# Completion counting for the query-part write-out to DRAM in a cross-attention and mixture-of-experts kernel

A Trainium2 kernel in raw Bass, reviewed for correctness before it was run.

## The reference

~~~python
import numpy as np
import jax
import jax.numpy as jnp
def _softmax(x, axis=-1):
    return jax.nn.softmax(x, axis=axis)
def _gelu(x):
    return jax.nn.gelu(x, approximate=True)
def _silu(x):
    return jax.nn.silu(x)
def _sigmoid(x):
    return jax.nn.sigmoid(x)
def _layernorm(x, axis=-1, eps=1e-05):
    m = jnp.mean(x, axis=axis, keepdims=True)
    v = jnp.var(x, axis=axis, keepdims=True)
    return (x - m) / jnp.sqrt(v + eps)
def _scatter_add(tgt, idx, src, axis=0):
    return tgt.at[idx].add(src)
def _segment_sum(src, seg, n):
    return jax.ops.segment_sum(src, seg, n)
kernel_name = 'mk_xattn_ffn_d1_seqx_r4_97787a'
def setup_inputs(seed: int=0):
    np.random.seed(seed)
    _w = jnp.asarray
    def _rec_inputs():
        import jax
        import jax.numpy as jnp
        _rk = jax.random.key(seed)
        x = 7.22e-05 + 1 * jax.random.normal(jax.random.fold_in(_rk, 1), (8, 256, 256), jnp.float32)
        _lenS = 256 - jax.random.randint(jax.random.fold_in(_rk, 7), (8,), 0, max(1, 256 // 4) + 1, jnp.int32)
        _lenS2 = 77 - jax.random.randint(jax.random.fold_in(_rk, 8), (8,), 0, max(1, 77 // 4) + 1, jnp.int32)
        _ctx_768P = jax.random.normal(jax.random.fold_in(_rk, 11), (8, 16, 192), jnp.float32)
        _ctx_768c = jax.random.dirichlet(jax.random.fold_in(_rk, 511), 0.3 * jnp.ones((16,), jnp.float32), (8, 77))
        _ctx_768t = jnp.einsum('bsk,bkd->bsd', _ctx_768c, _ctx_768P)
        _ctx_768t = _ctx_768t * jax.lax.rsqrt(jnp.mean(jnp.square(_ctx_768t)) + 1e-12) * 0.953939
        ctx_768 = -0.000191848 + 0.999787 * (_ctx_768t + 0.3 * jax.random.normal(jax.random.fold_in(_rk, 611), (8, 77, 192), jnp.float32))
        return (x, ctx_768)
    x, ctx_768 = _rec_inputs()
    def _L0_xattn_setup():
        import math
        import jax, jax.numpy as jnp
        import numpy as np
        B, SQ, SKV = (4, 512, 512)
        D_EMBED, D_CROSS, D_ATT, N_HEADS = (256, 192, 256, 16)
        D_HEAD = D_ATT // N_HEADS
        def _split_heads(t):
            b, s, _ = t.shape
            return t.reshape(b, s, N_HEADS, D_HEAD).transpose(0, 2, 1, 3)
        key = jax.random.key(seed)
        ks = jax.random.split(key, 10)
        s_e = 1.0 / math.sqrt(D_EMBED)
        s_c = 1.0 / math.sqrt(D_CROSS)
        s_a = 1.0 / math.sqrt(D_ATT)
        return {'x': jax.random.normal(ks[0], (B, SQ, D_EMBED), jnp.float32), 'y': jax.random.normal(ks[1], (B, SKV, D_CROSS), jnp.float32), 'Wq': jax.random.normal(ks[2], (D_EMBED, D_ATT), jnp.float32) * s_e, 'bq': jax.random.normal(ks[3], (D_ATT,), jnp.float32) * 0.01, 'Wk': jax.random.normal(ks[4], (D_CROSS, D_ATT), jnp.float32) * s_c, 'bk': jax.random.normal(ks[5], (D_ATT,), jnp.float32) * 0.01, 'Wv': jax.random.normal(ks[6], (D_CROSS, D_ATT), jnp.float32) * s_c, 'bv': jax.random.normal(ks[7], (D_ATT,), jnp.float32) * 0.01, 'Wo': jax.random.normal(ks[8], (D_ATT, D_EMBED), jnp.float32) * s_a, 'bo': jax.random.normal(ks[9], (D_EMBED,), jnp.float32) * 0.01}
    _L0_xattn_all = _L0_xattn_setup()
    _L0_xattn_in = {k: v for k, v in _L0_xattn_all.items() if k in ('Wq', 'bq', 'Wk', 'bk', 'Wv', 'bv', 'Wo', 'bo')}
    del _L0_xattn_all
    def _L0_ffn_setup():
        import jax, jax.numpy as jnp
        import numpy as np
        B, S, H, E = (4, 512, 256, 8)
        key = jax.random.key(seed)
        k1, k2, k3 = jax.random.split(key, 3)
        scale_w = 1.0 / np.sqrt(H)
        return {'x': jax.random.normal(k1, (B, S, H), dtype=jnp.float32), 'router_w': jax.random.normal(k2, (H, E), dtype=jnp.float32) * scale_w, 'router_b': jnp.zeros((E,), dtype=jnp.float32), 'expert_w': jax.random.normal(k3, (E, H, H), dtype=jnp.float32) * scale_w, 'expert_b': jnp.zeros((E, H), dtype=jnp.float32)}
    _L0_ffn_all = _L0_ffn_setup()
    _L0_ffn_in = {k: v for k, v in _L0_ffn_all.items() if k in ('router_w', 'router_b', 'expert_w', 'expert_b')}
    del _L0_ffn_all
    return {'x': x, 'ctx_768': ctx_768, 'L0_xattn_Wq': _L0_xattn_in['Wq'], 'L0_xattn_bq': _L0_xattn_in['bq'], 'L0_xattn_Wk': _L0_xattn_in['Wk'], 'L0_xattn_bk': _L0_xattn_in['bk'], 'L0_xattn_Wv': _L0_xattn_in['Wv'], 'L0_xattn_bv': _L0_xattn_in['bv'], 'L0_xattn_Wo': _L0_xattn_in['Wo'], 'L0_xattn_bo': _L0_xattn_in['bo'], 'L0_ffn_router_w': _L0_ffn_in['router_w'], 'L0_ffn_router_b': _L0_ffn_in['router_b'], 'L0_ffn_expert_w': _L0_ffn_in['expert_w'], 'L0_ffn_expert_b': _L0_ffn_in['expert_b']}
def reference(x, ctx_768, L0_xattn_Wq, L0_xattn_bq, L0_xattn_Wk, L0_xattn_bk, L0_xattn_Wv, L0_xattn_bv, L0_xattn_Wo, L0_xattn_bo, L0_ffn_router_w, L0_ffn_router_b, L0_ffn_expert_w, L0_ffn_expert_b):
    import jax
    import jax.numpy as jnp
    def _L0_xattn_ref(x, y, Wq, bq, Wk, bk, Wv, bv, Wo, bo):
        import math
        import jax, jax.numpy as jnp
        import numpy as np
        B, SQ, SKV = (4, 512, 512)
        D_EMBED, D_CROSS, D_ATT, N_HEADS = (256, 192, 256, 16)
        D_HEAD = D_ATT // N_HEADS
        def _split_heads(t):
            b, s, _ = t.shape
            return t.reshape(b, s, N_HEADS, D_HEAD).transpose(0, 2, 1, 3)
        q = _split_heads(x @ Wq + bq)
        k = _split_heads(y @ Wk + bk)
        v = _split_heads(y @ Wv + bv)
        scale = 1.0 / math.sqrt(D_HEAD)
        scores = jnp.einsum('bhqd,bhkd->bhqk', q, k) * scale
        weights = jax.nn.softmax(scores, axis=-1)
        out = jnp.einsum('bhqk,bhkd->bhqd', weights, v)
        out = out.transpose(0, 2, 1, 3).reshape(x.shape[0], x.shape[1], D_ATT)
        return out @ Wo + bo
    def _L0_ffn_ref(x, router_w, router_b, expert_w, expert_b):
        import jax, jax.numpy as jnp
        import numpy as np
        B, S, H, E = (4, 512, 256, 8)
        b, s, h = x.shape
        xt = x.reshape(b * s, h)
        logits = xt @ router_w + router_b
        probs = jax.nn.softmax(logits, axis=-1)
        gate = jnp.max(probs, axis=-1)
        idx = jnp.argmax(probs, axis=-1)
        out_all = jnp.einsum('th,ehd->ted', xt, expert_w) + expert_b[None, :, :]
        e_out = jnp.take_along_axis(out_all, idx[:, None, None], axis=1)[:, 0, :]
        y = gate[:, None] * e_out
        return y.reshape(b, s, h)
    x = x + _L0_xattn_ref(_layernorm(x, axis=-1), ctx_768, L0_xattn_Wq, L0_xattn_bq, L0_xattn_Wk, L0_xattn_bk, L0_xattn_Wv, L0_xattn_bv, L0_xattn_Wo, L0_xattn_bo)
    x = x + _L0_ffn_ref(_layernorm(x, axis=-1), L0_ffn_router_w, L0_ffn_router_b, L0_ffn_expert_w, L0_ffn_expert_b)
    return x
_drawn_inputs = setup_inputs
def setup_inputs(seed=0):
    import zlib
    import numpy as np
    out = dict(_drawn_inputs(seed))
    spreads = {'L0_ffn_router_b': (0.0, 0.1), 'L0_ffn_expert_b': (0.0, 0.1)}
    factors = {'L0_xattn_bq': 7.229, 'L0_xattn_bk': 8.0, 'L0_xattn_bv': 2.707}
    for name, (base, spread) in spreads.items():
        noise = np.random.default_rng([zlib.crc32(name.encode()), seed]).standard_normal(out[name].shape)
        drawn = base * np.exp(spread * noise) if base else spread * noise
        out[name] = jnp.asarray(drawn.astype(out[name].dtype))
    for name, factor in factors.items():
        out[name] = (out[name] * factor).astype(out[name].dtype)
    return out
~~~

## The kernel before

This version failed with a semaphore race:

~~~text
SemaphoreRace: SP (I-75) waits for semaphore $133 s_qwr >= 16, which can be met by SP (I-71) (incremented it to 16) and also by SP (I-73) (incremented it to 32): on hardware the wait may pass after either.
~~~

~~~python
from contextlib import ExitStack
import concourse.bass as bass
from concourse import mybir
ALU = mybir.AluOpType
ACT = mybir.ActivationFunctionType
F32 = mybir.dt.float32
BF16 = mybir.dt.bfloat16
AX_X = mybir.AxisListType.X
P = 128
def xattn_moe_kernel(nc, x, ctx_in, wq, bq, wk, bk, wv, bv, wo, bo, router_w, router_b, expert_w, expert_b, out):
    B, SQ, DM = x.shape
    _, SK, DC = ctx_in.shape
    NE = router_w.shape[1]
    HEADS = 16
    DH = DM // HEADS
    C = DM // P
    HC = P // DH
    T = SQ // P
    NT = B * T
    CC = 2
    DCC = DC // CC
    HB = B // 2
    EPS = 1e-5
    QBLK, KBLK = (0, 0, 0, 1, 1, 2), (0, 1, 2, 0, 1, 0)
    NBLK = len(QBLK)
    QRING = 3
    SCALE = DH ** -0.5
    assert DM == 256 and SQ == 256 and T == 2 and C == 2 and B % 2 == 0
    x_v = x.rearrange("b (p i) d -> b p i d", i=T)
    out_v = out.rearrange("b (p i) d -> b p i d", i=T)
    q_dram = nc.dram_tensor("q_parts", (B, 3, DM, SQ), BF16, kind="Internal").ap()
    k_dram = nc.dram_tensor("k_parts", (3, DM, B * SK), BF16, kind="Internal").ap()
    with ExitStack() as ctx:
        def sb(name, shape, dt=F32):
            return ctx.enter_context(nc.sbuf_tensor(name, shape, dt))
        def sem(name):
            return ctx.enter_context(nc.semaphore(name))
        bank = [ctx.enter_context(nc.psum_tensor(f"bank{i}", [P, 512], F32)) for i in range(2)]
        s_ps = ctx.enter_context(nc.psum_tensor("s_ps", [P, 4, 512], F32))
        pv_ps = [ctx.enter_context(nc.psum_tensor(f"pv{i}", [P, 512], F32)) for i in range(2)]
        ident = sb("ident", [P, P])
        identb = sb("identb", [P, P], BF16)
        sel = sb("sel", [P, HEADS, SK], BF16)
        onespair = sb("onespair", [P, 2, 32])
        iota_e = sb("iota_e", [P, NE])
        eps_half = sb("eps_half", [P, 2])
        wq_sb = sb("wq_sb", [P, C, DM])
        wk_sb = sb("wk_sb", [DCC, CC, DM])
        wv_sb = sb("wv_sb", [DCC, CC, DM])
        wo_sb = sb("wo_sb", [P, C, DM])
        wr_sb = sb("wr_sb", [P, C, NE])
        we_sb = sb("we_sb", [P, C, NE, DM])
        bq_sb = sb("bq_sb", [P, C])
        bq_s = sb("bq_s", [P, C])
        bk_sb = sb("bk_sb", [P, C])
        bv_sb = sb("bv_sb", [SK, DM])
        bo_sb = sb("bo_sb", [P, DM])
        br_sb = sb("br_sb", [P, NE])
        be_sb = sb("be_sb", [P, NE, DM])
        ctx_sb = sb("ctx_sb", [SK, B, DC])
        ctxT = sb("ctxT", [DCC, CC, B * SK])
        kT = sb("kT", [P, C, B * SK])
        kr = sb("kr", [P, C, B * SK])
        kpart = sb("kpart", [P, 3, C, B * SK], BF16)
        kst = sb("kst", [NBLK * DH, HEADS, B * SK], BF16)
        q32 = sb("q32", [P, 2, C, SQ])
        qr = sb("qr", [P, 2, C, SQ])
        qpart = sb("qpart", [P, 2, 3, C, SQ], BF16)
        qst = sb("qst", [NBLK * DH, QRING, HEADS, SQ], BF16)
        vpad = sb("vpad", [P, B, HEADS, 32])
        x_sb = sb("x_sb", [P, B, T, DM])
        stats = sb("stats", [P, B, T, 6])
        mv = sb("mv", [P, B, T, 2])
        rstd = sb("rstd", [P, B, T])
        xn = sb("xn", [P, 2, T, DM])
        xnT = sb("xnT", [P, 2, C, SQ])
        smax = sb("smax", [P, 2, T, HEADS])
        nmax = sb("nmax", [P, 2, T, 2 * HEADS], BF16)
        nmaxT = sb("nmaxT", [P, 2, SQ], BF16)
        probs = sb("probs", [P, 4, 4, SQ])
        rden = sb("rden", [P, 2, SQ])
        attnT = sb("attnT", [P, 2, C, SQ])
        stats2 = sb("stats2", [P, B, T, 6])
        mv2 = sb("mv2", [P, B, T, 2])
        rstd2 = sb("rstd2", [P, B, T])
        xn2T = sb("xn2T", [P, C, B * SQ])
        lg = sb("lg", [P, NT, NE])
        lgm = sb("lgm", [P, NT, NE])
        elg = sb("elg", [P, NT, NE])
        lmx = sb("lmx", [P, NT])
        idx = sb("idx", [P, NT])
        cand = sb("cand", [P, NT, NE])
        gate = sb("gate", [P, NT])
        ohg = sb("ohg", [P, NT, NE])
        names = ("ones ident_z const wk wv wq bkq bv ctx wo bo router we be sem_bqs "
                 "ctxT ctxT_sb kT kT_sb kh kr km kl kwr krd xT xT_sb q q_sb qh qr qm ql qwr v v_sb vpad_z probs_z nmaxT_z "
                 "bn mv rstd xn xbo "
                 "mx smax nmh nml nmT nmT_sb st exp pv rdenp attn wo_ps x2 bn2 mv2 rstd2 xn2 x2T x2T_sb "
                 "lg_ps lg rt elg ffn acc ymine out").split()
        S = {n: sem("s_" + n) for n in names}
        s_qrd = [sem(f"s_qrd{i}") for i in range(QRING)]
        s_x = [sem(f"s_xload{b}") for b in range(B)]
        def jobs_of(b):
            mx = [("mx", b + 1, k) for k in range(T * HEADS // 4)] + [("nm", b + 1, 0)] if b + 1 < B else []
            done = b >= 1
            groups = [mx[0:3], mx[3:6] + [("wo", b - 1, 0)] * done, mx[6:8] + [("x2T", b - 1, 0)] * done,
                      mx[8:9] + [("lg", b - 1, 0)] * done]
            return groups
        sched = [[("mx", 0, k) for k in range(T * HEADS // 4)] + [("nm", 0, 0)]]
        for b in range(B):
            sched += jobs_of(b)
        sched.append([("wo", B - 1, 0), ("x2T", B - 1, 0), ("lg", B - 1, 0)])
        def freed_by(job):
            kind, b, k = job
            return {"mx": (S["smax"], 8 * b + k + 1), "nm": (S["nmT_sb"], b + 1), "wo": (S["x2"], b + 1),
                    "x2T": (S["x2T_sb"], b + 1), "lg": (S["lg"], b + 1)}[kind]
        flat = [j for g in sched for j in g]
        slot_of = {j: n % 2 for n, j in enumerate(flat)}
        before = {j: (flat[n - 2] if n >= 2 else None) for n, j in enumerate(flat)}
        block = ctx.enter_context(nc.Block())
        @block.sync
        def _(sp):
            for b in range(B):
                sp.dma_start(x_sb[:, b, :, :], x_v[b]).then_inc(s_x[b], 16)
                if b == 0:
                    sp.dma_start(wq_sb[:], wq.rearrange("(c p) n -> p c n", p=P)).then_inc(S["wq"], 16)
            sp.wait_ge(S["kl"], 2 * 1)
            sp.dma_start(k_dram.rearrange("t (c p) k -> p t c k", p=P), kpart[:]).then_inc(S["kwr"], 16)
            sp.wait_ge(S["kwr"], 16)
            for i, part in enumerate(KBLK):
                sp.dma_start(kst[i * DH:(i + 1) * DH], k_dram[part].rearrange("(h d) k -> d h k", d=DH)).then_inc(S["krd"], 16)
            def query_out(b):
                sp.wait_ge(S["ql"], b + 1)
                sp.dma_start(q_dram[b].rearrange("t (c p) s -> p t c s", p=P), qpart[:, b % 2]).then_inc(S["qwr"], 16)
            def query_rows(b):
                if b >= QRING:
                    sp.wait_ge(S["st"], 4 * (b - QRING + 1))
                sp.wait_ge(S["qwr"], 16 * (b + 1))
                for i, part in enumerate(QBLK):
                    sp.dma_start(qst[i * DH:(i + 1) * DH, b % QRING],
                                 q_dram[b, part].rearrange("(h d) s -> d h s", d=DH)).then_inc(s_qrd[b % QRING], 16)
            for b in range(B):
                query_out(b)
                if 1 <= b <= QRING:
                    query_rows(b - 1)
            sp.dma_start(wo_sb[:], wo.rearrange("(c p) n -> p c n", p=P)).then_inc(S["wo"], 16)
            sp.dma_start(bo_sb[:], bo.unsqueeze(0).broadcast_to([P, DM])).then_inc(S["bo"], 16)
            sp.dma_start(wr_sb[:], router_w.rearrange("(c p) n -> p c n", p=P)).then_inc(S["router"], 16)
            sp.dma_start(br_sb[:], router_b.unsqueeze(0).broadcast_to([P, NE])).then_inc(S["router"], 16)
            for c in range(C):
                sp.dma_start(we_sb[:, c], expert_w[:, c * P:(c + 1) * P, :].rearrange("e p n -> p e n")).then_inc(S["we"], 16)
            sp.dma_start(be_sb[:].rearrange("p e n -> p (e n)"),
                         expert_b.rearrange("e n -> (e n)").unsqueeze(0).broadcast_to([P, NE * DM])).then_inc(S["be"], 16)
            for b in range(QRING, B):
                query_rows(b)
            for t in range(NT):
                sp.wait_ge(S["acc"], (2 * NE + 0) * (t + 1))
                if t % T == T - 1:
                    sp.dma_start(out_v[t // T], x_sb[:, t // T, :, :]).then_inc(S["out"], 16)
            sp.wait_ge(S["out"], 16 * B)
        @block.gpsimd
        def _(pool):
            g = nc.gpsimd
            g.memset(ident[:], 0.0).then_inc(S["ident_z"], 1)
            g.memset(identb[:], 0.0).then_inc(S["ident_z"], 1)
            g.memset(sel[:], 0.0).then_inc(S["ident_z"], 1)
            g.memset(onespair[:], 0.0).then_inc(S["ident_z"], 1)
            g.memset(eps_half[:], -0.5).then_inc(S["ident_z"], 1)
            g.iota(iota_e[:], pattern=[[1, NE]], base=0, channel_multiplier=0,
                   allow_small_or_imprecise_dtypes=True).then_inc(S["ident_z"], 1)
            pool.wait_ge(S["ident_z"], 6)
            for m in (ident, identb):
                g.affine_select(out=m[:], in_=m[:], compare_op=ALU.not_equal, fill=1.0, base=0,
                                pattern=[[-1, P]], channel_multiplier=1).then_inc(S["const"], 1)
            for par in range(2):
                g.memset(onespair[:, par, 16 * par:16 * par + 16], 1.0).then_inc(S["const"], 1)
            g.memset(vpad[:], 0.0).then_inc(S["vpad_z"], 1)
            for half in range(2):
                if half:
                    pool.wait_ge(S["const"], 5)
                g.affine_select(out=sel[:], in_=sel[:], compare_op=ALU.not_equal, fill=1.0, base=-HEADS * half,
                                pattern=[[-1, HEADS], [0, SK]], channel_multiplier=1).then_inc(S["const"], 1)
            g.memset(nmaxT[:], 0.0).then_inc(S["nmaxT_z"], 1)
            def inv_std(b, mv_, rstd_, ready, done):
                pool.wait_ge(S[ready], b + 1)
                g.tensor_tensor(rstd_[:, b, :], mv_[:, b, :, 1], eps_half[:, 0:T], ALU.pow).then_inc(S[done], 1)
            pool.wait_ge(S["const"], 6)
            def query_low(b):
                pool.wait_ge(S["qm"], b + 1)
                g.tensor_tensor(qpart[:, b % 2, 2], qr[:, b % 2], qpart[:, b % 2, 1], ALU.subtract).then_inc(S["ql"], 1)
            for b in range(B):
                inv_std(b, mv, rstd, "mv", "rstd")
                if b >= 1:
                    query_low(b - 1)
            query_low(B - 1)
            for b in range(B):
                pool.wait_ge(S["xn"], T * (b + 1))
                if b == 0:
                    pool.wait_ge(S["bo"], 16)
                g.tensor_tensor(x_sb[:, b], x_sb[:, b], bo_sb[:].unsqueeze(1).broadcast_to([P, T, DM]),
                                ALU.add).then_inc(S["xbo"], 1)
            for b in range(B):
                inv_std(b, mv2, rstd2, "mv2", "rstd2")
        @block.scalar
        def _(act):
            a = nc.scalar
            act.dma_start(ctx_sb[:], ctx_in.rearrange("b s d -> s b d")).then_inc(S["ctx"], 16)
            act.dma_start(wk_sb[:], wk.rearrange("(c p) n -> p c n", p=DCC)).then_inc(S["wk"], 16)
            act.dma_start(bk_sb[:], bk.rearrange("(c p) -> p c", p=P), allow_slow_non_contiguous=True).then_inc(S["bkq"], 16)
            act.dma_start(bq_sb[:], bq.rearrange("(c p) -> p c", p=P), allow_slow_non_contiguous=True).then_inc(S["bkq"], 16)
            act.dma_start(wv_sb[:], wv.rearrange("(c p) n -> p c n", p=DCC)).then_inc(S["wv"], 16)
            act.dma_start(bv_sb[:], bv.unsqueeze(0).broadcast_to([SK, DM])).then_inc(S["bv"], 16)
            act.wait_ge(S["bkq"], 32)
            a.mul(bq_s[:], bq_sb[:], SCALE).then_inc(S["sem_bqs"], 1)
            act.wait_ge(S["sem_bqs"], 1)
            for n in range(4):
                c, half = n // 2, n % 2
                act.wait_ge(S["ctxT"], n + 1)
                a.copy(ctxT[:, c, half * HB * SK:(half + 1) * HB * SK],
                       s_ps[0:DCC, n, 0:HB * SK]).then_inc(S["ctxT_sb"], 1)
            kbanks = [bank[0], bank[1], pv_ps[0], pv_ps[1]]
            for n in range(4):
                half, m = n // 2, n % 2
                act.wait_ge(S["kT"], n + 1)
                a.activation(kT[:, m, half * HB * SK:(half + 1) * HB * SK], kbanks[n][:, 0:HB * SK], ACT.Identity,
                             bias=bk_sb[:, m:m + 1]).then_inc(S["kT_sb"], 1)
            act.wait_ge(S["kT_sb"], 4)
            a.copy(kpart[:, 0], kT[:]).then_inc(S["kh"], 1)
            for b in range(B):
                act.wait_ge(S["xT"], b + 1)
                if b >= 2:
                    act.wait_ge(S["q"], b - 1)
                a.copy(xnT[:, b % 2].rearrange("p c s -> p (c s)"), bank[b % 2][:]).then_inc(S["xT_sb"], 1)
                act.wait_ge(S["q"], b + 1)
                for m in range(C):
                    if b >= 2:
                        act.wait_ge(S["qr"], b - 1)
                    a.activation(q32[:, b % 2, m], s_ps[:, b % 2, m * SQ:(m + 1) * SQ], ACT.Identity,
                                 bias=bq_s[:, m:m + 1], scale=SCALE).then_inc(S["q_sb"], 1)
                act.wait_ge(S["q_sb"], 2 * (b + 1))
                if b >= 2:
                    act.wait_ge(S["qwr"], 16 * (b - 1))
                a.copy(qpart[:, b % 2, 0], q32[:, b % 2]).then_inc(S["qh"], 1)
            def copy_nmaxT(b):
                act.wait_ge(S["nmT"], b + 1)
                if b == 0:
                    act.wait_ge(S["nmaxT_z"], 1)
                if b >= 2:
                    act.wait_ge(S["st"], 4 * (b - 1))
                src = bank[slot_of[("nm", b, 0)]][0:2 * HEADS, 0:P].bitcast(BF16)
                a.copy(nmaxT[0:2 * HEADS, b % 2, :], src).then_inc(S["nmT_sb"], 1)
            def copy_x2T(b):
                act.wait_ge(S["x2T"], b + 1)
                a.copy(xn2T[:, :, b * SQ:(b + 1) * SQ],
                       bank[slot_of[("x2T", b, 0)]][:].rearrange("p (c s) -> p c s", c=C)).then_inc(S["x2T_sb"], 1)
            copy_nmaxT(0)
            act.wait_ge(S["probs_z"], 1)
            for b in range(B):
                for q in range(4):
                    n = 4 * b + q
                    act.wait_ge(S["st"], n + 1)
                    if n >= 4:
                        act.wait_ge(S["pv"], (n - 4) // 2 + 1)
                    a.activation(probs[0:SK, n % 4].rearrange("p (a j) s -> p a (j s)", a=2),
                                 s_ps[0:SK, 2 * (n % 2):2 * (n % 2) + 2, :], ACT.Exp).then_inc(S["exp"], 1)
                    if q == 2 and b >= 1:
                        copy_x2T(b - 1)
                if b + 1 < B:
                    copy_nmaxT(b + 1)
            copy_x2T(B - 1)
            act.wait_ge(S["rt"], 2)
            a.activation(elg[:], lgm[:], ACT.Exp).then_inc(S["elg"], 1)
        @block.vector
        def _(dve):
            v = nc.vector
            def layer_norm(b, src, stats_, mv_, rstd_, names_, first):
                bn_, mv_n, rstd_n, xn_n = names_
                for i in range(T):
                    v.bn_stats(stats_[:, b, i, :], src[:, b, i, :]).then_inc(S[bn_], 1)
                for i in range(T):
                    dve.wait_ge(S[bn_], T * b + i + 1)
                    last = v.bn_aggr(mv_[:, b, i, :], stats_[:, b, i, :])
                    last.then_inc(S[bn_ + "a"], 1)
                dve.wait_ge(S[bn_ + "a"], T * (b + 1))
                v.tensor_scalar(mv_[:, b, :, 1], mv_[:, b, :, 1], EPS, None, ALU.add).then_inc(S[mv_n], 1)
            def normalise(b, src, mv_, rstd_, rstd_n, xn_n):
                dve.wait_ge(S[rstd_n], b + 1)
                for i in range(T):
                    v.tensor_scalar(xn[:, b % 2, i, :], src[:, b, i, :], mv_[:, b, i, 0:1], rstd_[:, b, i:i + 1],
                                    ALU.subtract, ALU.mult).then_inc(S[xn_n], 1)
            v.memset(probs[64:P], 0.0).then_inc(S["probs_z"], 1)
            S["bna"], S["bn2a"] = sem("s_bna"), sem("s_bn2a")
            def key_parts():
                dve.wait_ge(S["kh"], 1)
                v.tensor_tensor(kr[:], kT[:], kpart[:, 0], ALU.subtract).then_inc(S["kr"], 1)
                dve.wait_ge(S["kr"], 1)
                v.tensor_copy(kpart[:, 1], kr[:]).then_inc(S["km"], 1)
                dve.wait_ge(S["km"], 1)
                v.tensor_tensor(kpart[:, 2], kr[:], kpart[:, 1], ALU.subtract).then_inc(S["kl"], 2)
            def query_parts(b):
                dve.wait_ge(S["qh"], b + 1)
                if b >= 2:
                    dve.wait_ge(S["ql"], b - 1)
                v.tensor_tensor(qr[:, b % 2], q32[:, b % 2], qpart[:, b % 2, 0], ALU.subtract).then_inc(S["qr"], 1)
                dve.wait_ge(S["qr"], b + 1)
                v.tensor_copy(qpart[:, b % 2, 1], qr[:, b % 2]).then_inc(S["qm"], 1)
            for b in range(B + 2):
                if b == 1:
                    key_parts()
                if b >= 2:
                    query_parts(b - 2)
                if b < B:
                    dve.wait_ge(s_x[b], 16)
                    layer_norm(b, x_sb, stats, mv, rstd, ("bn", "mv", "rstd", "xn"), True)
                if b == 1:
                    dve.wait_ge(S["vpad_z"], 1)
                    dve.wait_ge(S["bv"], 16)
                if b < B:
                    if b >= 2:
                        dve.wait_ge(S["xT"], b - 1)
                    normalise(b, x_sb, mv, rstd, "rstd", "xn")
                if 1 <= b <= B:
                    n = b - 1
                    dve.wait_ge(S["v"], n + 1)
                    for par in range(2):
                        v.tensor_tensor(
                            vpad[0:SK, n].rearrange("p (j r) e -> p j r e", r=2)[:, :, par, 16 * par:16 * par + 16],
                            s_ps[0:SK, 2 + n % 2, 0:DM].rearrange("p (j r e) -> p j r e", r=2, e=DH)[:, :, par, :],
                            bv_sb[:].rearrange("p (j r e) -> p j r e", r=2, e=DH)[:, :, par, :],
                            ALU.add).then_inc(S["v_sb"], 1)
            def max_jobs(b, ks):
                for k in ks:
                    i, grp = k // 4, k % 4
                    dve.wait_ge(S["mx"], 8 * b + k + 1)
                    if b >= 2 and k == 0:
                        dve.wait_ge(S["nml"], b - 1)
                    v.tensor_reduce(smax[:, b % 2, i, 4 * grp:4 * grp + 4],
                                    bank[slot_of[("mx", b, k)]][:, 0:4 * SK].rearrange("p (h k) -> p h k", k=SK),
                                    AX_X, ALU.max).then_inc(S["smax"], 1)
            def neg_max(b):
                dve.wait_ge(S["smax"], 8 * (b + 1))
                if b >= 2:
                    dve.wait_ge(S["nmT"], b - 1)
                v.tensor_scalar(nmax[:, b % 2, :, 0:HEADS], smax[:, b % 2], -1.0, None, ALU.mult).then_inc(S["nmh"], 1)
                dve.wait_ge(S["nmh"], b + 1)
                v.scalar_tensor_tensor(out=nmax[:, b % 2, :, HEADS:2 * HEADS], in0=smax[:, b % 2], scalar=-1.0,
                                       in1=nmax[:, b % 2, :, 0:HEADS], op0=ALU.mult, op1=ALU.subtract).then_inc(S["nml"], 1)
            def divide(b, c):
                n = 2 * b + c
                dve.wait_ge(S["pv"], n + 1)
                if n >= 1:
                    dve.wait_ge(S["attn"], n)
                v.reciprocal(rden[:, c], pv_ps[c][:, SQ:2 * SQ]).then_inc(S["rdenp"], 1)
                dve.wait_ge(S["rdenp"], n + 1)
                if b >= 2:
                    dve.wait_ge(S["wo_ps"], b - 1)
                v.tensor_tensor(attnT[:, b % 2, c], pv_ps[c][:, 0:SQ], rden[:, c], ALU.mult).then_inc(S["attn"], 1)
            def residual(b):
                dve.wait_ge(S["wo_ps"], b + 1)
                dve.wait_ge(S["xbo"], b + 1)
                v.tensor_tensor(x_sb[:, b], bank[slot_of[("wo", b, 0)]][:].rearrange("p (i d) -> p i d", i=T),
                                x_sb[:, b], ALU.add).then_inc(S["x2"], 1)
                dve.wait_ge(S["x2"], b + 1)
                layer_norm(b, x_sb, stats2, mv2, rstd2, ("bn2", "mv2", "rstd2", "xn2"), False)
            def norm2(b):
                if b >= 2:
                    dve.wait_ge(S["x2T"], b - 1)
                normalise(b, x_sb, mv2, rstd2, "rstd2", "xn2")
            def logits(b):
                dve.wait_ge(S["lg_ps"], b + 1)
                v.tensor_tensor(lg[:, T * b:T * b + T],
                                bank[slot_of[("lg", b, 0)]][:, 0:T * NE].rearrange("p (i e) -> p i e", i=T),
                                br_sb[:].unsqueeze(1).broadcast_to([P, T, NE]), ALU.add).then_inc(S["lg"], 1)
            max_jobs(0, range(8))
            neg_max(0)
            dve.wait_ge(S["router"], 32)
            for b in range(B):
                if b >= 1:
                    divide(b - 1, 1)
                if b + 1 < B:
                    max_jobs(b + 1, range(0, 6))
                if b >= 1:
                    residual(b - 1)
                if b + 1 < B:
                    max_jobs(b + 1, range(6, 8))
                    neg_max(b + 1)
                if b >= 1:
                    norm2(b - 1)
                divide(b, 0)
                if b >= 1:
                    logits(b - 1)
            divide(B - 1, 1)
            residual(B - 1)
            norm2(B - 1)
            logits(B - 1)
            dve.wait_ge(S["lg"], B)
            v.tensor_reduce(lmx[:], lg[:], AX_X, ALU.max).then_inc(S["rt"], 1)
            dve.wait_ge(S["rt"], 1)
            v.tensor_tensor(lgm[:], lg[:], lmx[:].unsqueeze(2).broadcast_to([P, NT, NE]), ALU.subtract).then_inc(S["rt"], 1)
            dve.wait_ge(S["rt"], 2)
            v.tensor_scalar(cand[:], lgm[:], 0.0, float(NE), ALU.is_lt, ALU.mult).then_inc(S["rt"], 1)
            dve.wait_ge(S["rt"], 3)
            v.tensor_tensor(cand[:], cand[:], iota_e[:].unsqueeze(1).broadcast_to([P, NT, NE]), ALU.add).then_inc(S["rt"], 1)
            dve.wait_ge(S["rt"], 4)
            v.tensor_reduce(idx[:], cand[:], AX_X, ALU.min).then_inc(S["rt"], 1)
            dve.wait_ge(S["rt"], 5)
            v.tensor_tensor(ohg[:], cand[:], idx[:].unsqueeze(2).broadcast_to([P, NT, NE]), ALU.is_equal).then_inc(S["rt"], 1)
            dve.wait_ge(S["elg"], 1)
            v.tensor_reduce(gate[:], elg[:], AX_X, ALU.add).then_inc(S["rt"], 1)
            dve.wait_ge(S["rt"], 7)
            v.reciprocal(gate[:], gate[:]).then_inc(S["rt"], 1)
            dve.wait_ge(S["rt"], 8)
            v.tensor_tensor(ohg[:], ohg[:], gate[:].unsqueeze(2).broadcast_to([P, NT, NE]), ALU.mult).then_inc(S["rt"], 1)
            dve.wait_ge(S["rt"], 9)
            dve.wait_ge(S["be"], 16)
            n = 0
            for t in range(NT):
                y = x_sb[:, t // T, t % T, :]
                for e in range(NE):
                    if n:
                        dve.wait_ge(S["acc"], n)
                    v.scalar_tensor_tensor(out=y, in0=be_sb[:, e, :], scalar=ohg[:, t, e:e + 1], in1=y,
                                           op0=ALU.mult, op1=ALU.add).then_inc(S["acc"], 1)
                    n += 1
                    g = (NE // 2) * t + e // 2
                    dve.wait_ge(S["ffn"], g + 1)
                    dve.wait_ge(S["acc"], n)
                    v.scalar_tensor_tensor(out=y, in0=s_ps[:, g % 4, (e % 2) * DM:(e % 2 + 1) * DM],
                                           scalar=ohg[:, t, e:e + 1], in1=y,
                                           op0=ALU.mult, op1=ALU.add).then_inc(S["acc"], 1)
                    n += 1
        @block.tensor
        def _(pe):
            m_ = nc.tensor.matmul
            pe.wait_ge(S["const"], 2)
            pe.wait_ge(S["ctx"], 16)
            for n in range(4):
                c, half = n // 2, n % 2
                for b in range(HB):
                    last = nc.tensor.transpose(s_ps[0:DCC, n, b * SK:(b + 1) * SK],
                                               ctx_sb[:, half * HB + b, c * DCC:(c + 1) * DCC], ident[0:SK, 0:SK])
                last.then_inc(S["ctxT"], 1)
            kbanks = [bank[0], bank[1], pv_ps[0], pv_ps[1]]
            pe.wait_ge(S["wk"], 16)
            for n in range(4):
                half, m = n // 2, n % 2
                pe.wait_ge(S["ctxT_sb"], half + 3)
                for c in range(CC):
                    last = m_(kbanks[n][:, 0:HB * SK], wk_sb[:, c, m * P:(m + 1) * P],
                              ctxT[:, c, half * HB * SK:(half + 1) * HB * SK], start=(c == 0), stop=(c == CC - 1))
                last.then_inc(S["kT"], 1)
            pe.wait_ge(S["wv"], 16)
            pe.wait_ge(S["wq"], 16)
            pe.wait_ge(S["ctxT_sb"], 4)
            def values(b):
                if b >= 2:
                    pe.wait_ge(S["v_sb"], 2 * (b - 1))
                for c in range(CC):
                    last = m_(s_ps[0:SK, 2 + b % 2, 0:DM], ctxT[:, c, b * SK:(b + 1) * SK], wv_sb[:, c, :],
                              start=(c == 0), stop=(c == CC - 1))
                last.then_inc(S["v"], 1)
            def x_transposes(b):
                pe.wait_ge(S["xn"], T * (b + 1))
                if b >= 2:
                    pe.wait_ge(S["xT_sb"], b - 1)
                else:
                    pe.wait_ge(S["kT_sb"], b + 1)
                for c in range(C):
                    for i in range(T):
                        last = nc.tensor.transpose(bank[b % 2][:, c * SQ + i * P:c * SQ + (i + 1) * P],
                                                   xn[:, b % 2, i, c * P:(c + 1) * P], ident[:])
                last.then_inc(S["xT"], 1)
            def queries(b):
                pe.wait_ge(S["xT_sb"], b + 1)
                if b >= 2:
                    pe.wait_ge(S["q_sb"], 2 * (b - 1))
                for m in range(C):
                    for c in range(C):
                        last = m_(s_ps[:, b % 2, m * SQ:(m + 1) * SQ], wq_sb[:, c, m * P:(m + 1) * P],
                                  xnT[:, b % 2, c, :], start=(c == 0), stop=(c == C - 1))
                last.then_inc(S["q"], 1)
            for b in range(B):
                x_transposes(b)
                values(b)
                queries(b)
            def job(j):
                kind, b, k = j
                dst = bank[slot_of[j]]
                if before[j] is not None:
                    pe.wait_ge(*freed_by(before[j]))
                if kind == "mx":
                    i, grp = k // 4, k % 4
                    c, h0 = grp // 2, 4 * (grp % 2)
                    pe.wait_ge(s_qrd[b % QRING], 16 * NBLK * (b // QRING + 1))
                    for j in range(4):
                        last = m_(dst[:, j * SK:(j + 1) * SK], qst[:, b % QRING, HC * c + h0 + j, i * P:(i + 1) * P],
                                  kst[:, HC * c + h0 + j, b * SK:(b + 1) * SK], start=True, stop=True)
                    last.then_inc(S["mx"], 1)
                elif kind == "nm":
                    pe.wait_ge(S["nml"], b + 1)
                    d = dst[0:2 * HEADS, 0:P].bitcast(BF16)
                    for i in range(T):
                        last = nc.tensor.transpose(d[:, i * P:(i + 1) * P], nmax[:, b % 2, i, :], identb[:])
                    last.then_inc(S["nmT"], 1)
                elif kind == "wo":
                    pe.wait_ge(S["attn"], 2 * (b + 1))
                    for i in range(T):
                        for c in range(C):
                            last = m_(dst[:, i * DM:(i + 1) * DM], attnT[:, b % 2, c, i * P:(i + 1) * P], wo_sb[:, c, :],
                                      start=(c == 0), stop=(c == C - 1))
                    last.then_inc(S["wo_ps"], 1)
                elif kind == "x2T":
                    pe.wait_ge(S["xn2"], T * (b + 1))
                    for c in range(C):
                        for i in range(T):
                            last = nc.tensor.transpose(dst[:, c * SQ + i * P:c * SQ + (i + 1) * P],
                                                       xn[:, b % 2, i, c * P:(c + 1) * P], ident[:])
                    last.then_inc(S["x2T"], 1)
                else:
                    pe.wait_ge(S["x2T_sb"], b + 1)
                    for i in range(T):
                        for c in range(C):
                            last = m_(dst[:, i * NE:(i + 1) * NE], xn2T[:, c, b * SQ + i * P:b * SQ + (i + 1) * P],
                                      wr_sb[:, c, :], start=(c == 0), stop=(c == C - 1))
                    last.then_inc(S["lg_ps"], 1)
            def scores(n):
                b, c, par = n // 4, n % 4 // 2, n % 2
                if n >= 2:
                    pe.wait_ge(S["exp"], n - 1)
                for j in range(4):
                    hl = 2 * j + par
                    dst = s_ps[0:SK, 2 * (n % 2) + j // 2, (j % 2) * SQ:(j % 2 + 1) * SQ]
                    m_(dst, kst[:, HC * c + hl, b * SK:(b + 1) * SK], qst[:, b % QRING, HC * c + hl, :],
                       start=True, stop=False)
                    last = m_(dst, sel[:, HC * c + hl, :], nmaxT[:, b % 2, :], start=False, stop=True)
                last.then_inc(S["st"], 1)
            def weighted(n):
                b, c, par = n // 4, n % 4 // 2, n % 2
                pe.wait_ge(S["exp"], n + 1)
                if par == 0 and b >= 1:
                    pe.wait_ge(S["attn"], 2 * (b - 1) + c + 1)
                for j in range(4):
                    m_(pv_ps[c][32 * j:32 * j + 32, 0:SQ], vpad[:, b, HC * c + 2 * j + par, :], probs[:, n % 4, j, :],
                       start=(par == 0), stop=(par == 1))
                if par == 1:
                    for r in range(2):
                        for j in range(4):
                            last = m_(pv_ps[c][32 * j:32 * j + 32, SQ:2 * SQ], onespair[:, r, :],
                                      probs[:, (n - 1 + r) % 4, j, :], start=(r == 0), stop=(r == 1))
                    last.then_inc(S["pv"], 1)
            pe.wait_ge(S["q_sb"], 2 * B)
            pe.wait_ge(S["v_sb"], 2 * B)
            pe.wait_ge(S["krd"], 16 * NBLK)
            pe.wait_ge(S["const"], 6)
            for j in sched[0]:
                job(j)
            pe.wait_ge(S["wo"], 16)
            pe.wait_ge(S["router"], 32)
            for n in range(4 * B):
                b = n // 4
                if n % 4 == 0:
                    pe.wait_ge(S["nmT_sb"], b + 1)
                scores(n)
                if n >= 1:
                    weighted(n - 1)
                for j in sched[1 + n]:
                    job(j)
            weighted(4 * B - 1)
            for j in sched[-1]:
                job(j)
            pe.wait_ge(S["we"], 16 * C)
            pe.wait_ge(S["exp"], 4 * B)
            for t in range(NT):
                for e2 in range(NE // 2):
                    g = (NE // 2) * t + e2
                    if g >= 4:
                        pe.wait_ge(S["acc"], 4 * (g - 4) + 4)
                    for c in range(C):
                        last = m_(s_ps[:, g % 4, :], xn2T[:, c, t * P:(t + 1) * P],
                                  we_sb[:, c, 2 * e2:2 * e2 + 2, :].rearrange("p e n -> p (e n)"),
                                  start=(c == 0), stop=(c == C - 1))
                    last.then_inc(S["ffn"], 1)
_INS = ['x', 'ctx_768', 'L0_xattn_Wq', 'L0_xattn_bq', 'L0_xattn_Wk', 'L0_xattn_bk', 'L0_xattn_Wv', 'L0_xattn_bv',
        'L0_xattn_Wo', 'L0_xattn_bo', 'L0_ffn_router_w', 'L0_ffn_router_b', 'L0_ffn_expert_w', 'L0_ffn_expert_b']
_OUTS = [((8, 256, 256), 'float32')]
def kernel(**inputs):
    import numpy as _np
    import concourse.bacc as _bacc
    from concourse import mybir as _mybir
    from concourse.bass_utils import run_bass_kernel_spmd as _run
    nc = _bacc.Bacc("TRN2", target_bir_lowering=False, num_devices=1)
    arrays, args = {}, []
    for name in _INS:
        a = _np.ascontiguousarray(inputs[name])
        arrays[f"in_{name}_dram"] = a
        args.append(nc.dram_tensor(f"in_{name}_dram", a.shape, _mybir.dt.from_np(a.dtype), kind="ExternalInput").ap())
    for i, (shape, dtype) in enumerate(_OUTS):
        dt = _mybir.dt.from_np(_np.dtype(dtype))
        args.append(nc.dram_tensor(f"out_{i}_dram", shape, dt, kind="ExternalOutput").ap())
    xattn_moe_kernel(nc, *args)
    r = _run(nc, [arrays], core_ids=[0])
    got = tuple(r.results[0][f"out_{i}_dram"] for i in range(len(_OUTS)))
    return got[0]
~~~

## The change

The kernel splits queries and keys into three bf16 parts, writes them to DRAM, and reads them back stacked on 96 partitions so that one bf16 matmul gives a near-fp32 score. The query parts go out through a two-slot buffer, `qpart[:, b % 2]`. The change gives each slot its own completion semaphore, `s_qwr[b % 2]`, and recomputes the thresholds of the DRAM read-back on SP and of the slot reuse on ACT. Write-outs of neighbouring batches may then stay in flight together without sharing a count.

~~~diff
--- before.py
+++ after.py
@@ -92,13 +92,14 @@
         cand = sb("cand", [P, NT, NE])
         gate = sb("gate", [P, NT])
         ohg = sb("ohg", [P, NT, NE])
         names = ("ones ident_z const wk wv wq bkq bv ctx wo bo router we be sem_bqs "
-                 "ctxT ctxT_sb kT kT_sb kh kr km kl kwr krd xT xT_sb q q_sb qh qr qm ql qwr v v_sb vpad_z probs_z nmaxT_z "
+                 "ctxT ctxT_sb kT kT_sb kh kr km kl kwr krd xT xT_sb q q_sb qh qr qm ql v v_sb vpad_z probs_z nmaxT_z "
                  "bn mv rstd xn xbo "
                  "mx smax nmh nml nmT nmT_sb st exp pv rdenp attn wo_ps x2 bn2 mv2 rstd2 xn2 x2T x2T_sb "
                  "lg_ps lg rt elg ffn acc ymine out").split()
         S = {n: sem("s_" + n) for n in names}
+        s_qwr = [sem(f"s_qwr{i}") for i in range(2)]
         s_qrd = [sem(f"s_qrd{i}") for i in range(QRING)]
         s_x = [sem(f"s_xload{b}") for b in range(B)]
         def jobs_of(b):
             mx = [("mx", b + 1, k) for k in range(T * HEADS // 4)] + [("nm", b + 1, 0)] if b + 1 < B else []
@@ -130,13 +131,13 @@
             for i, part in enumerate(KBLK):
                 sp.dma_start(kst[i * DH:(i + 1) * DH], k_dram[part].rearrange("(h d) k -> d h k", d=DH)).then_inc(S["krd"], 16)
             def query_out(b):
                 sp.wait_ge(S["ql"], b + 1)
-                sp.dma_start(q_dram[b].rearrange("t (c p) s -> p t c s", p=P), qpart[:, b % 2]).then_inc(S["qwr"], 16)
+                sp.dma_start(q_dram[b].rearrange("t (c p) s -> p t c s", p=P), qpart[:, b % 2]).then_inc(s_qwr[b % 2], 16)
             def query_rows(b):
                 if b >= QRING:
                     sp.wait_ge(S["st"], 4 * (b - QRING + 1))
-                sp.wait_ge(S["qwr"], 16 * (b + 1))
+                sp.wait_ge(s_qwr[b % 2], 16 * (b // 2 + 1))
                 for i, part in enumerate(QBLK):
                     sp.dma_start(qst[i * DH:(i + 1) * DH, b % QRING],
                                  q_dram[b, part].rearrange("(h d) s -> d h s", d=DH)).then_inc(s_qrd[b % QRING], 16)
             for b in range(B):
@@ -238,9 +239,9 @@
                     a.activation(q32[:, b % 2, m], s_ps[:, b % 2, m * SQ:(m + 1) * SQ], ACT.Identity,
                                  bias=bq_s[:, m:m + 1], scale=SCALE).then_inc(S["q_sb"], 1)
                 act.wait_ge(S["q_sb"], 2 * (b + 1))
                 if b >= 2:
-                    act.wait_ge(S["qwr"], 16 * (b - 1))
+                    act.wait_ge(s_qwr[b % 2], 16 * (b // 2))
                 a.copy(qpart[:, b % 2, 0], q32[:, b % 2]).then_inc(S["qh"], 1)
             def copy_nmaxT(b):
                 act.wait_ge(S["nmT"], b + 1)
                 if b == 0:
~~~

## The check

The check is the build for the chip, then a run in the instruction-level simulator with its race detector on. The run must end, and the outputs must be finite and agree with the reference within bounds. The ways it can end:

A. it passes
B. a data race: two accesses to the same memory (SBUF, PSUM or DRAM) that nothing orders, a PSUM bank conflict among them
C. a semaphore race: a wait that different increments can meet, or an increment or clear that is not ordered with a wait and can change what the wait sees
D. deadlock or hang: instructions wait on each other for ever, whether the build finds the cycle, the simulator stops, or the run times out
E. NaN or inf turns up in an output or on the way
F. wrong values: finite, but they differ from the reference by more than the check allows
G. a read of memory that was never written or still holds another tile's data, or an access out of bounds
H. the build refuses the kernel: no space, an operand or instruction that the hardware rules do not allow, or a check of the builder such as low-precision accumulation
I. the chip stops the program with an error

## The review, before the run

**Semaphore counts, `s_qwr`.** Batches 0, 2, 4, 6 raise `s_qwr[0]` to 16, 32, 48, 64. Batches 1, 3, 5, 7 do the same on `s_qwr[1]`. `query_rows(b)` waits for `16 * (b // 2 + 1)`, which is the value after write-out b. ACT waits for `16 * (b // 2)`, the value after write-out b-2. No reference to `S["qwr"]` remains.

**Can two write-outs of one parity be in flight together?** Before write-out b is issued, ACT has waited for write-out b-2 and then raised `qh`. DVE follows with `qr` and `qm`, Pool raises `ql`, and SP's `sp.wait_ge(S["ql"], b + 1)` comes last. Increments of one semaphore are therefore strictly ordered.

**Early read-backs.** SP issues out0, out1, rows0, out2, rows1, out3, rows2. At rows0 only out0 has touched `s_qwr[0]`. At rows1 only out1 has touched `s_qwr[1]`. At rows2 `s_qwr[0]` needs 32, and out4 comes later in SP's program.

**Late read-backs, the place that deserves the least trust.** rows3 waits for `s_qwr[1] >= 32` after out5 and out7 were issued, and their completions are not ordered with this wait. However, out5 could be issued only after ACT saw 32 for batch 5, so out3 is already known complete. The same holds for rows4 (48, with out6 issued) and rows5 (48, with out7 issued). A detector that orders increments by causality accepts this. One that only compares outstanding DMAs would not.

**`s_qrd` ring.** Each use adds six DMAs, 96 in all, and PE waits for `16 * NBLK * (b // QRING + 1)`, the full total. The next six wait on `st >= 4*(b-2)`. That count follows both PE's wait and the last score matmul that read the slot.

**`qpart`, `qr`, `q32` reuse.** Part 0 is guarded by `s_qwr`, and parts 1 and 2 inherit that through `qh` and `qm`. `qr` is guarded by `ql >= b-1`, and `q32` by `qr >= b-1`.

**DRAM.** `q_dram[b]` and `k_dram` are each written once and read after a full completion count.

**Deadlock.** In phase one, Pool's `query_low(b-2)` precedes `inv_std(b)`, and DVE supplies `qm` before it asks for that `rstd`. In phase two, rows3 needs `st >= 4`, and mx(3) is first wanted in batch 2's groups. `wo` and `router` are loaded before SP blocks on `st`. The DVE order (max 0–5, residual, max 6–7, neg_max, norm2, divide, logits) agrees with PE's job order.

**PSUM.** The two bank tensors, the four banks of `s_ps` and the two `pv_ps` fill all eight banks. Job banks are freed through `freed_by(before[j])`. Scores alternate bank pairs under `exp >= n-1`. `pv_ps` reuse waits on `attn`. Start flags in a shared bank fall only after the previous group is finished there, and the four `pv_ps` groups lie in different quadrants.

**Initialisation.** Rows 77–127 of `probs` and `vpad` are zeroed, `nmaxT` is zeroed before its 32 rows are copied, and `sel` is built in two waited steps. The six DMAs fill all 96 partitions of `kst` and `qst`.

**FFN counts.** Each pair of experts adds four to `acc`. PE's `4 * (g - 4) + 4` and SP's `16 * (t + 1)` both match.

**Space.** SBUF use is about 206 KiB per partition, unchanged. The change adds one semaphore, for about 85 in all.

**Numerics.** The six block products keep every term down to about 2^-24. The row maximum is carried as a bf16 pair and cancels in the softmax. A router near-tie could flip one token's expert, but the error is near fp32 level.

Chances: A 80%, B 4%, C 8%, D 2%, E 1%, F 3%, G 1%, H 1%, I 0%.

Forecast: A.

## The result

The version passed the check.

## Why

The earlier run decides where the fault was. It stopped at an SP wait for `s_qwr >= 16`, with increments from I-71 (to 16) and I-73 (to 32) both able to meet it. The only SP wait on that semaphore with threshold 16 is the one in `query_rows(0)`. SP issues the write-outs of batches 0 and 1 before it, and both raised the same semaphore.

After the change, `.then_inc(s_qwr[b % 2], 16)` counts each parity apart. At `query_rows(0)` only write-out 0 can have touched `s_qwr[0]`, and at `query_rows(1)` only write-out 1 can have touched `s_qwr[1]`. At `query_rows(2)` the even count must be 32, and write-out 4 comes later in SP's program.

Within one parity, the ACT line `act.wait_ge(s_qwr[b % 2], 16 * (b // 2))` keeps the increments in order. The chain from that wait to the next write-out of the parity is as follows.
- ACT's copy raises `qh`.
- DVE raises `qr` and then `qm`.
- Pool's subtract raises `ql`.
- SP passes `sp.wait_ge(S["ql"], b + 1)` and issues write-out b.

So write-out b starts only after write-out b-2 has counted in full. The same line keeps ACT from overwriting `qpart[:, b % 2, 0]` while it is still being sent.

The late read-backs depend on this chain. `query_rows(3)` waits for `s_qwr[1] >= 32` after write-outs 5 and 7 were issued. Batch 7's ACT wait needed 48, so write-outs 1, 3 and 5 were complete before write-out 7 began. SP's threshold of 32 is therefore met before SP reaches it, and write-out 7 cannot be what meets it. `query_rows(4)` needs 48, and batch 6's ACT wait needed 48. `query_rows(5)` needs 48, and batch 7's ACT wait needed 48. `query_rows(6)` and `query_rows(7)` need 64, the final count.

Small slips would have undone this (none of them run):
- An ACT threshold of `16 * (b // 2 + 1)` would deadlock. In code order the ACT wait stands before the copy that raises `qh`, and SP's write-out b stands behind `ql`. ACT would wait for a write-out that itself needs that copy.
- A threshold of `16 * (b // 2 - 1)` would allow two write-outs of one parity in flight, so a count could be met by the wrong one, and `qpart` could be overwritten while it is being read.
- Leaving `16 * (b + 1)` in `query_rows` would ask for 128 at b = 7, while each semaphore ends at 64. SP would already stop for good at an earlier batch.

The read-back ring holds for a separate reason. PE waits for `16 * NBLK * (b // QRING + 1)`, the full total of six transfers. The next six into that slot wait for `4 * (b - QRING + 1)` on `st`, which the last reader of the slot raises.

The earlier run stopped at the first reported wait, so it says little about the code behind it. The passing run covers the rest: score, softmax, residual, router and expert phases in this order of events. It does not settle how large the numerical margin is, or whether the detector would have objected to the late read-backs without the ACT wait.

## On a chip

The Trainium skill's DMA page supports the repair: it reports stale reads on trn2 when two DMAs in flight shared a semaphore, and advises one semaphore per in-flight slot. Nothing shown is a run on a chip, so timing there is open. So is the router's choice at near-ties, which may shift if the chip rounds differently from the simulator.

## The review in hindsight

The forecast was right. The deciding step was to follow the chain from ACT's `s_qwr` wait through `qh`, `qm` and `ql` to SP's next write-out, and to test the late read-backs with numbers instead of stopping at the early ones. It named `query_rows(3)` to `query_rows(5)` as the place that deserves the least trust and closed them with the ACT thresholds.

One statement is loose. The review says of write-outs 5 and 7 that "their completions are not ordered with this wait". Of these two, write-out 5 cannot still be in flight there, because batch 7's ACT wait for 48 shows write-out 5 complete before write-out 7 is issued. This makes the place safer than described and changes nothing in the forecast. On the review's open doubt about the detector, the pass shows that it accepted these late waits, although a later write-out on the same semaphore had been issued. Whether that write-out was still outstanding in the run is not shown.

## What to carry to other kernels

When DMAs that may be in flight together raise one semaphore, an intermediate threshold does not tell which of them has finished. The Trainium skill's page on DMA says to give each in-flight slot its own semaphore. After such a split, recompute every threshold per slot, and find the wait that keeps two transfers of one slot from overlapping. Check also the waits that come late, after further transfers on the same semaphore have been issued: for each, look for an earlier wait that proves its count before the further transfer starts.
